# A change to a kernel

A Trainium2 kernel in raw Bass. Each change is traced through the code before it is run; then its result is given, and at the end why.

## The inputs

From the reference program:

~~~python
kernel_name = 'mk_adj_ffn_d1_adj_r2_26b363'
_drawn_inputs = setup_inputs
def setup_inputs(seed: int=0):
    np.random.seed(seed)
    _w = jnp.asarray
    def _rec_inputs():
        import jax
        import jax.numpy as jnp
        _gk = jax.random.key(seed)
        x = -0.0005207 + 1.001 * jax.random.normal(jax.random.fold_in(_gk, 1), (32, 256, 256), jnp.float32)
        _a = jax.random.bernoulli(jax.random.fold_in(_gk, 2), 0.015625, (32, 256, 256))
        adj = _a.astype(jnp.int32)
        return (x, adj)
    x, adj = _rec_inputs()
    def _L0_gnn_setup():
        import jax, jax.numpy as jnp
        import numpy as np
        NEG_INF = -1e+30
        NEG_SLOPE = 0.2
        key = jax.random.key(seed)
        k1, k2, k3, k4, k5 = jax.random.split(key, 5)
        B, N, D, H = (2, 1024, 256, 8)
        k = D // H
        return {'x': jax.random.normal(k1, (B, N, D), dtype=jnp.float32), 'A': jax.random.randint(k2, (B, N, N), 0, 2, dtype=jnp.int32), 'W_proj': jax.random.normal(k3, (D, D), dtype=jnp.float32) * (1.0 / np.sqrt(D)), 'W_att': jax.random.normal(k4, (H, 2 * k), dtype=jnp.float32) * (1.0 / np.sqrt(2 * k)), 'b_att': jax.random.normal(k5, (H,), dtype=jnp.float32) * 0.01}
    _L0_gnn_all = _L0_gnn_setup()
    _L0_gnn_in = {k: v for k, v in _L0_gnn_all.items() if k in ('W_proj', 'W_att', 'b_att')}
    del _L0_gnn_all
    def _L0_ffn_setup():
        import jax, jax.numpy as jnp
        import numpy as np
        B, C, IN_LEN, OUT_LEN, E, TOP_K, N_I = (1, 4096, 256, 256, 8, 2, 16)
        key = jax.random.key(seed)
        ks = jax.random.split(key, 8)
        w = lambda k, shape, sc=0.02: jax.random.normal(k, shape, dtype=jnp.float32) * sc
        return {'x': jax.random.normal(ks[0], (B, C, IN_LEN), dtype=jnp.float32), 'Ins_tk': jax.random.normal(ks[1], (B, N_I, OUT_LEN), dtype=jnp.float32), 'gate_w': w(ks[2], (IN_LEN, E)), 'expert_w': w(ks[3], (E, IN_LEN, OUT_LEN)), 'expert_b': jnp.zeros((E, OUT_LEN), dtype=jnp.float32), 'gamma_w': w(ks[4], (E, OUT_LEN)), 'beta_w': w(ks[5], (E, OUT_LEN, OUT_LEN)), 'rmod_w': w(ks[6], (OUT_LEN, E))}
    _L0_ffn_all = _L0_ffn_setup()
    _L0_ffn_in = {k: v for k, v in _L0_ffn_all.items() if k in ('Ins_tk', 'gate_w', 'expert_w', 'expert_b', 'gamma_w', 'beta_w', 'rmod_w')}
    del _L0_ffn_all
    return {'x': x, 'adj': adj, 'L0_gnn_W_proj': _L0_gnn_in['W_proj'], 'L0_gnn_W_att': _L0_gnn_in['W_att'], 'L0_gnn_b_att': _L0_gnn_in['b_att'], 'L0_ffn_Ins_tk': _L0_ffn_in['Ins_tk'], 'L0_ffn_gate_w': _L0_ffn_in['gate_w'], 'L0_ffn_expert_w': _L0_ffn_in['expert_w'], 'L0_ffn_expert_b': _L0_ffn_in['expert_b'], 'L0_ffn_gamma_w': _L0_ffn_in['gamma_w'], 'L0_ffn_beta_w': _L0_ffn_in['beta_w'], 'L0_ffn_rmod_w': _L0_ffn_in['rmod_w']}
def setup_inputs(seed=0):
    import zlib
    import numpy as np
    out = dict(_drawn_inputs(seed))
    spreads = {'L0_ffn_expert_b': (0.0, 0.8)}
    factors = {'L0_gnn_b_att': 22.269,
     'L0_ffn_Ins_tk': 2.781,
     'L0_ffn_gate_w': 3.451,
     'L0_ffn_expert_w': 8.0,
     'L0_ffn_gamma_w': 8.0,
     'L0_ffn_beta_w': 2.882,
     'L0_ffn_rmod_w': 6.505}
    for name, (base, spread) in spreads.items():
        noise = np.random.default_rng([zlib.crc32(name.encode()), seed]).standard_normal(out[name].shape)
        drawn = base * np.exp(spread * noise) if base else spread * noise
        out[name] = jnp.asarray(drawn.astype(out[name].dtype))
    for name, factor in factors.items():
        out[name] = (out[name] * factor).astype(out[name].dtype)
    return out
~~~

## The kernel

This version passes the check below. Parts that the changes do not touch are left out, as marked.

~~~python
from contextlib import ExitStack
import concourse.bass as bass
from concourse import mybir
F32 = mybir.dt.float32
F32R = mybir.dt.float32r
BF16 = mybir.dt.bfloat16
I32 = mybir.dt.int32
ALU = mybir.AluOpType
ACT = mybir.ActivationFunctionType
AX = mybir.AxisListType
P = 128
EPS = 1e-5
SLOPE = 0.2
# ... lines 14 to 17 left out
RING = 8
PARTS = 3
LAG = 5
def program(nc, x, adj, W_proj, W_att, b_att, ins_tk, gate_w, expert_w, expert_b, gamma_t, beta_w, rmod_w, out):
    G, N, D = x.shape
    H, two_k = W_att.shape
    KH = two_k // 2
    E = gate_w.shape[1]
    NI = ins_tk.shape[1]
    T = N // P
    K = D // P
    HA = 2 * H
# ... lines 30 to 32 left out
    with ExitStack() as ctx:
# ... lines 34 to 39 left out
        x_all = sb("x_all", [P, G, T, D])
# ... lines 41 to 44 left out
        ident = sb("ident", [P, P])
# ... lines 46 to 52 left out
        batt = sb("batt", [P, H])
# ... lines 54 to 82 left out
        stats = sb("stats", [P, T, 6])
        mv = sb("mv", [P, T, 2])
        vare = sb("vare", [P, T])
        mhalf = sb("mhalf", [P, T])
        rstd = sb("rstd", [P, T])
        xn = sb("xn", [P, T, D])
        xTh = sb("xTh", [P, K, T, P], F32R)
        xTl = sb("xTl", [P, K, T, P], F32R)
        stats2 = sb("stats2", [P, T, 6])
        mv2 = sb("mv2", [P, T, 2])
        vare2 = sb("vare2", [P, T])
        rstd2 = sb("rstd2", [P, T])
        xf = sb("xf", [P, T, D])
        fTh = sb("fTh", [P, 2, K, T, P], F32R)
        fTl = sb("fTl", [P, 2, K, T, P], F32R)
        xh1 = sb("xh1", [P, 2, T, H, X1])
        ab = sb("ab", [P, T, HA])
        asrc2 = sb("asrc2", [P, 2, T, H])
        negb = sb("negb", [P, 2, T, H])
        beta2 = sb("beta2", [P, T, H, 2])
        rho = sb("rho", [P, 2, T, H])
        mb = sb("mb", [P, T, T, P], BF16)
        mtn = sb("mtn", [P, 2, T, N], BF16)
        mt = sb("mt", [P, 2, T, N], BF16)
        arow = sb("arow", [H, N])
        xe = sb("xe", [P, T, H, 2, X1])
        xp = sb("xp", [P, 2, T, PARTS, H * 2 * X1], BF16)
        sbc = sb("sbc", [P, 2, D])
        nt = sb("nt", [P, T, H, X1])
        nn = sb("nn", [P, T, H, X1])
        emp = sb("emp", [P, T, 1])
        dsum = sb("dsum", [P, T, H])
        rden = sb("rden", [P, T, H])
        oo = sb("oo", [P, T, D])
# ... lines 117 to 143 left out
        acc2 = sb("acc2", [P, 2, T, D])
        acc = acc2[:, 0]
        yfold = sb("yfold", [P, 2, T, D])
        bT, bX, bS = bank("bT"), bank("bX"), bank("bS")
# ... lines 148 to 165 left out
        s.update(zip(slow_names.split(), (s[n] for n in fast_names.split())))
        assert len(slow_names.split()) <= len(fast_names.split())
        def held(eng, name, value, const=("id_one", 2)):
            if isinstance(value, int):
                eng.wait_ge(s[name], value)
            else:
                register = eng.to_reg(value)
                eng.wait_ge(s[const[0]], const[1])
                eng.wait_ge(s[name], register)
# ... lines 175 to 189 left out
        def _(sp):
            def load_x(g, slot):
                sp.dma_start(x_all[:, slot], x[g].rearrange("(p t) d -> p t d", t=T)).then_inc(s["x_in"], 16)
            def load_adj(g, slot):
                sp.dma_start(adj_ring[:, slot], adj[g].rearrange("(p t) n -> p t n", t=T)).then_inc(s["adj_in"], 16)
            sp.dma_start(Wp[:, :, 0:D], W_proj.rearrange("(k p) o -> p k o", p=P)).then_inc(s["w_in"], 16)
            sp.dma_start(Watt[:, :, :, :].rearrange("p h c k -> p (h c k)"),
                         W_att.rearrange("h k -> (h k)").partition_broadcast(P)).then_inc(s["att_in"], 16)
            sp.dma_start(batt[:, :], b_att.partition_broadcast(P)).then_inc(s["att_in"], 16)
            load_x(0, 0)
            load_adj(0, 0)
            sp.dma_start(insr[:, :], ins_tk[0]).then_inc(s["small_in"], 16)
            sp.dma_start(gate[:, :, :], gate_w.rearrange("(k p) e -> p k e", p=P)).then_inc(s["small_in"], 16)
            sp.dma_start(rmod[:, :, :], rmod_w.rearrange("(k p) e -> p k e", p=P)).then_inc(s["small_in"], 16)
            sp.dma_start(gammaT[:, :, :], gamma_t.rearrange("(k p) e -> p k e", p=P)).then_inc(s["small_in"], 16)
            sp.dma_start(expb[:, :], expert_b).then_inc(s["small_in"], 16)
            for k in range(K):
                sp.dma_start(big[:, k], expert_w[:, k * P:(k + 1) * P].rearrange("e p d -> p e d")).then_inc(s["exp_in"], 16)
            for k in range(K):
                sp.dma_start(beta_sb[:, k], beta_w[:, k * P:(k + 1) * P].rearrange("e p d -> p e d")).then_inc(s["beta_in"], 16)
            def body(par, a, b, r, c, d, f):
                if a is not None and not (isinstance(a, int) and a + 1 == G):
                    sp.wait_ge(s["x_in"], (a + 1) * 16)
                    load_x(a + 1, (a + 1) % RING)
                    sp.wait_ge(s["adj_in"], (a + 1) * 16)
# ... lines 215 to 223 stand in the diff
                        sp.wait_ge(s["bet_mm"], 1)
# ... lines 225 to 230 stand in the diff
            with sp.Else():
                sp.sem_inc(s["out_d"], 16)
                sp.wait_ge(s["bet_mm"], 1)
                for first, last in ((1, AR), (AR, G)):
                    with sp.Fori(first, last) as g:
                        sp.wait_ge(s["x_in"], g * 16)
                        load_x(g, g)
                        sp.wait_ge(s["w_in"], 16)
                        sp.wait_ge(s["adj_in"], g * 16)
                        if first == AR:
                            sp.wait_ge(s["mask1"], (g - AR + 1) * T)
                        load_adj(g, g % AR)
                with sp.Fori(0, G) as g:
                    sp.wait_ge(s["e_acc"], (g + 1) * T * E)
                    sp.dma_start(out[g].rearrange("(p t) d -> p t d", t=T), acc[:, :, :]).then_inc(s["out_d"], 16)
                sp.wait_ge(s["out_d"], (G + 1) * 16)
        @block.gpsimd
        def _(pool):
            pool.memset(ident[:, :], 0.0).then_inc(s["id_zero"], 1)
# ... lines 250 to 263 left out
            pool.affine_select(out=rowsel[:, 0:1], in_=rowsel[:, 0:1], compare_op=ALU.is_gt, fill=0.0, base=2 * E,
                               pattern=[[0, 1]], channel_multiplier=-1).then_inc(s["id_one"], 1)
            pool.affine_select(out=rowsel[:, 1:2], in_=rowsel[:, 1:2], compare_op=ALU.is_ge, fill=0.0, base=-2 * E,
                               pattern=[[0, 1]], channel_multiplier=1).then_inc(s["id_one"], 1)
            pool.wait_ge(s["id_one"], 4)
            pool.tensor_copy(ident16[:, :], ident[:, :]).then_inc(s["eye16"], 1)
            def rsqrt(pre, g, m, v, o):
                held(pool, pre + "_mv", (g + 1) * T)
                pool.tensor_scalar(v[:, :], m[:, :, 1], EPS, 1.0, ALU.add, ALU.mult).then_inc(s[pre + "_var"], 1)
                pool.wait_ge(s[pre + "_var"], g + 1)
                pool.tensor_tensor(o[:, :], v[:, :], mhalf[:, :], ALU.pow).then_inc(s[pre + "_rstd"], 1)
            def fold(t, g, q, n):
                y = ybuf[:, 3 * t:3 * t + 3]
                if n == 0:
                    pool.wait_ge(s["d_act"], g * 6 + (3 if t == 0 else 5))
                    pool.tensor_tensor(y[:, 0], y[:, 0], y[:, 1], ALU.add).then_inc(s["d_pool"], 1)
                if n == 1:
                    pool.wait_ge(s["d_act"], g * 6 + (4 if t == 0 else 6))
                    pool.wait_ge(s["d_pool"], g * 6 + 3 * t + 1)
                    pool.tensor_tensor(y[:, 0], y[:, 0], y[:, 2], ALU.add).then_inc(s["d_pool"], 1)
                    pool.wait_ge(s["d_pool"], g * 6 + 3 * t + 2)
# ... lines 285 to 320 stand in the diff
            with pool.If(fast_path(pool) == 1):
                iterations(pool, body)
            with pool.Else():
                with pool.Fori(0, G) as g:
                    mv_done = pool.to_reg((g + 1) * T)
                    pool.wait_ge(s["id_zero"], 2)
                    pool.wait_ge(s["mv_d"], mv_done)
                    pool.tensor_scalar(vare[:, :], mv[:, :, 1], EPS, None, ALU.add).then_inc(s["vare_d"], 1)
                    pool.wait_ge(s["vare_d"], g + 1)
                    pool.tensor_tensor(rstd[:, :], vare[:, :], mhalf[:, :], ALU.pow).then_inc(s["rstd_d"], 1)
                with pool.Fori(0, G) as g:
# ... lines 332 to 334 left out
                    pool.tensor_scalar(vare[:, :], mv[:, :, 1], EPS, None, ALU.add).then_inc(s["fvare_d"], 1)
                    pool.wait_ge(s["fvare_d"], g + 1)
                    pool.tensor_tensor(rstd[:, :], vare[:, :], mhalf[:, :], ALU.pow).then_inc(s["frstd_d"], 1)
        @block.scalar
        def _(act):
            act.preload_act_table(ACT.Exp)
            def body(par, a, b, r, c, d, f):
                other = 1 - par
                def scaled(k, y):
                    if d is None:
                        return
                    q, t = (k - 1) // T, (k - 1) % T
                    act.wait_ge(s["d_mm"], d * 9 + k + 1)
                    act.wait_ge(s["c_cmb"], d + 1)
                    if not (isinstance(d, int) and d == 0):
                        act.wait_ge(s["d_pool"], (d - 1) * 6 + 3 * (t + 1))
                    for i in range(2):
# ... lines 352 to 402 stand in the diff
                    act.activation(ex[:, :, :].rearrange("p t e -> p (t e)"), lgm[:, :, :].rearrange("p t e -> p (t e)"),
                                   ACT.Exp).then_inc(s["c_ex"], 1)
                scaled(6, 4)
                if c is not None:
                    act.wait_ge(s["c_cT"], c + 1)
                    act.activation(cT3[:, other].rearrange("e t n -> e (t n)"), bS[0:3 * E, 0:N], ACT.Copy).then_inc(s["c_cTs"], 1)
                scaled(8, 5)
            with act.If(fast_path(act) == 1):
                iterations(act, body)
            with act.Else():
                with act.Fori(0, G) as g:
                    act.wait_ge(s["xT_mm"], g + 1)
                    act.activation(xTh[:, :, :, :].rearrange("p k t n -> p (k t n)"), pT[:, :], ACT.Copy).then_inc(s["xTh_d"], 1)
                    act.wait_ge(s["xp_mm"], (g + 1))
                    for t, bk in enumerate((pA, pB)):
                        act.activation(xh[:, t, :], bk[:, 0:D], ACT.Copy).then_inc(s["xh_d"], 1)
                    for n in range(T * H):
                        act.wait_ge(s["l_d"], g * T * H + n + 1)
                        act.activation(prob[:, :], lsc[:, :], ACT.Exp, bias=rmax[:, 3:4], accum_out=psum_row[:, :]).then_inc(s["prob_d"], 1)
                        act.wait_ge(s["pT_mm"], g * T * H + n + 1)
                        act.activation(probT[:, :, :].rearrange("p t n -> p (t n)"), pT[:, 0:N], ACT.Copy).then_inc(s["pT_d"], 1)
# ... lines 424 to 432 left out
        def _(dve):
# ... lines 434 to 494 left out
            def body(par, a, b, r, c, d, f):
                other = 1 - par
                def targets(h):
                    if b is None:
                        return
                    if h == 0:
                        dve.wait_ge(s["abc_in"], (b + 1) * 16)
                        dve.wait_ge(s["a_mneg"], b + 1)
                    for u in range(T):
                        dve.scalar_tensor_tensor(Q[:, other, u, h, :], abc[:, other, h * N:(h + 1) * N],
                                                 negb[:, other, u, h:h + 1], mtn[:, other, u, :], ALU.is_gt, ALU.mult).then_inc(s["b_q"], 1)
                def experts(k, last):
                    if d is None:
                        return
                    q, t = (k - 1) // T, (k - 1) % T
                    dve.wait_ge(s["d_mm"], d * 9 + k + 1)
                    dve.wait_ge(s["d_dve"], d * 3 + 1)
                    dve.scalar_tensor_tensor(acc2[:, par, t, :], bE[k % 3][:, 0:D], cmb2[:, par, t, 2 * q:2 * q + 1],
                                             acc2[:, par, t, :], ALU.mult, ALU.add).then_inc(s["d_link"], 1)
                    dve.wait_ge(s["d_link"], d * 2 + last)
                    dve.scalar_tensor_tensor(acc2[:, par, t, :], bE[k % 3][:, D:2 * D], cmb2[:, par, t, 2 * q + 1:2 * q + 2],
                                             acc2[:, par, t, :], ALU.mult, ALU.add).then_inc(s["d_dve"], 1)
                def row_sums(t):
                    if r is None:
                        return
                    i = r * T + t + 1
                    sums = bR[:, :, 0:H // 2 * 2 * X1].rearrange("p f (h c) -> p f h c", c=2 * X1)
                    halves = nt[:, t].rearrange("p (f h) k -> p f h k", f=2)
                    dve.wait_ge(s["r_mm"], i)
                    dve.wait_ge(s["b_rho"], r + 1)
                    dve.tensor_tensor(halves, sums[:, :, :, 0:X1],
                                      rho[:, par, t, :].rearrange("p (f h) -> p f h", f=2).unsqueeze(3).broadcast_to([P, 2, H // 2, X1]),
                                      ALU.mult).then_inc(s["r_t0"], 1)
                    dve.wait_ge(s["r_t0"], i)
                    dve.tensor_tensor(nn[:, t].rearrange("p (f h) k -> p f h k", f=2), sums[:, :, :, X1:2 * X1], halves,
                                      ALU.subtract).then_inc(s["r_n"], 1)
                def row_weights(t):
                    if r is None:
                        return
                    i = r * T + t + 1
                    dve.wait_ge(s["r_n"], i)
                    dve.tensor_scalar(emp[:, t, :], nn[:, t, 0, KH:X1], 0.0, None, ALU.is_equal).then_inc(s["r_e"], 1)
                    dve.wait_ge(s["r_e"], i)
                    dve.tensor_scalar(dsum[:, t, :], nn[:, t, :, KH], emp[:, t, :], None, ALU.add).then_inc(s["r_ds"], 1)
                    dve.wait_ge(s["r_ds"], i)
                    dve.reciprocal(rden[:, t, :], dsum[:, t, :]).then_inc(s["r_rd"], 1)
                def row_out(t):
                    if r is None:
                        return
                    i = r * T + t + 1
                    dve.wait_ge(s["r_o"], i)
                    dve.wait_ge(s["b_Sb"], r + 1)
                    dve.scalar_tensor_tensor(oo[:, t, :], sbc[:, par, :], emp[:, t, :], oo[:, t, :], ALU.mult, ALU.add).then_inc(s["r_z"], 1)
# ... lines 548 to 619 stand in the diff
                    held(dve, "c_lg", c + 1)
                    for t in range(T):
                        dve.max(m8[:, t, :], lg[:, t, 0:E]).then_inc(s["c_m8"], 1)
# ... lines 623 to 630 stand in the diff
                    dve.wait_ge(s["c_ex"], c + 1)
                    dve.tensor_reduce(exs[:, :], ex[:, :, :], AX.X, ALU.add).then_inc(s["c_sum"], 1)
                    dve.wait_ge(s["c_rep"], (c + 1) * T)
                    dve.tensor_tensor(sel[:, :, :], rep[:, :, 0:E], lg[:, :, 0:E], ALU.not_equal).then_inc(s["c_sel"], 1)
# ... lines 635 to 637 left out
                    dve.tensor_tensor(exsel[:, :, :], ex[:, :, :], sel[:, :, :], ALU.mult).then_inc(s["c_es"], 1)
                    dve.wait_ge(s["c_es"], c + 1)
                    dve.wait_ge(s["c_rec"], c + 1)
                    dve.tensor_tensor(cmb2[:, other], exsel[:, :, :], rex[:, :].unsqueeze(2).broadcast_to([P, T, E]),
                                      ALU.mult).then_inc(s["c_cmb"], 1)
                    dve.wait_ge(s["c_cmb"], c + 1)
                    dve.tensor_copy(c3[:, :, 0, :].bitcast(F32R), cmb2[:, other]).then_inc(s["c_ch"], 1)
# ... lines 645 to 657 stand in the diff
            with dve.If(fast_path(dve) == 1):
                iterations(dve, body)
            with dve.Else():
                expert_parts()
                v_rows()
                with dve.Fori(0, G) as g:
                    dve.wait_ge(s["x_in"], (g + 1) * 16)
                    for t in range(T):
                        dve.bn_stats(stats[:, t, :], x_all[:, g, t, :]).then_inc(s["stats_d"], 1)
                    for t in range(T):
# ... lines 668 to 670 left out
                        dve.bn_aggr(mv[:, t, :], stats[:, t, :]).then_inc(s["mv_d"], 1)
                    dve.wait_ge(s["rstd_d"], g + 1)
                    for t in range(T):
                        dve.tensor_scalar(xn[:, t, :], x_all[:, g, t, :], mv[:, t, 0:1], rstd[:, t:t + 1], ALU.subtract,
                                          ALU.mult).then_inc(s["xn_d"], 1)
                    dve.wait_ge(s["xTh_d"], g + 1)
                    dve.tensor_tensor(xTl[:, :, :, :].rearrange("p k t n -> p (k t n)"), pT[:, :],
                                      xTh[:, :, :, :].rearrange("p k t n -> p (k t n)").bitcast(F32), ALU.subtract).then_inc(s["xTl_d"], 1)
# ... lines 679 to 765 left out
        def _(pe):
# ... lines 767 to 797 left out
            def body(par, a, b, r, c, d, f):
                other = 1 - par
# ... lines 800 to 804 left out
                def chunk(k):
                    if d is None:
                        return
                    freed = {0: ("d_act", 5, 1), 1: ("d_dve", 3, 1), 2: ("d_act", 6, 1), 3: ("d_dve", 1, 0),
                             4: ("d_act", 1, 0), 5: ("d_act", 2, 0), 6: ("d_act", 3, 0), 7: ("d_dve", 2, 0), 8: ("d_act", 4, 0)}
                    name, count, back = freed[k]
                    if not (back and isinstance(d, int) and d == 0):
                        pe.wait_ge(s[name], (d - back) * (3 if name == "d_dve" else 6) + count)
                    if k == 0:
                        if isinstance(d, int) and d == 0:
                            pe.wait_ge(s["v_sb"], 1)
                            pe.wait_ge(s["exp_lo"], 1)
                        held(pe, "c_cTs", d + 1)
                        for t in range(T):
                            mm = pe.matmul(bE[0][:, t * D:(t + 1) * D], cT3[:, par, t, :], V3[:, :], start=True, stop=True)
                    else:
                        q, t = (k - 1) // T, (k - 1) % T
                        if k == 1:
                            pe.wait_ge(s["c_lo"], d + 1)
                        mm = three(bE[k % 3][:, :], lambda j: fTh[:, par, j, t, :], lambda j: fTl[:, par, j, t, :],
                                   lambda j: Weh[:, j, 2 * q:2 * q + 2, :].rearrange("p e d -> p (e d)"),
                                   lambda j: Wel[:, j, 2 * q:2 * q + 2, :].rearrange("p e d -> p (e d)"))
                    mm.then_inc(s["d_mm"], 1)
                def neighbours(t, half):
# ... lines 829 to 833 left out
                    if half == 0 and not (isinstance(r, int) and r * T + t == 0):
                        pe.wait_ge(s["r_n"], r * T + t)
                    for h in range(H // 2 * half, H // 2 * (half + 1)):
                        at = h % (H // 2) * 2 * X1
                        for u in range(T):
                            for i in range(PARTS):
                                pe.matmul(bR[:, half, at:at + 2 * X1], Q[:, par, u, h, t * P:(t + 1) * P],
                                          xp[:, par, u, i, h * 2 * X1:(h + 1) * 2 * X1],
                                          start=at + u + i == 0, stop=False, skip_group_check=True)
                    for u in range(T):
                        for i in range(PARTS):
                            mm = pe.matmul(bR[:, half, 0:H * X1].rearrange("p (h c) -> p h c", c=2 * X1)[:, :, X1:2 * X1],
                                           mt[:, par, u, t * P:(t + 1) * P],
                                           xp[:, par, u, i, half * H * X1:(half + 1) * H * X1].rearrange("p (h c) -> p h c", c=2 * X1)[:, :, X1:2 * X1],
                                           start=False, stop=u == T - 1 and i == PARTS - 1, skip_group_check=True)
                    if half == 1:
                        mm.then_inc(s["r_mm"], 1)
# ... lines 851 to 883 stand in the diff
                    elif not (isinstance(a, int) and a == 0):
                        pe.wait_ge(s["a_row"], a)
                    for u in range(T):
# ... lines 887 to 895 stand in the diff
                        pe.wait_ge(s["c_cTs"], c)
                    if isinstance(c, int) and c == 0:
                        pe.wait_ge(s["gate_lo"], 1)
                    pe.wait_ge(s["c_lo"], c + 1)
# ... lines 900 to 926 stand in the diff
                    held(pe, "c_lTs", c + 1)
# ... lines 928 to 933 stand in the diff
                    held(pe, "c_c3", c + 1)
                    for t in range(T):
                        mm = pe.transpose(bS[0:3 * E, t * P:(t + 1) * P], c3[:, t].rearrange("p a b -> p (a b)"), ident[:, :])
                    mm.then_inc(s["c_cT"], 1)
                chunk(8)
                if isinstance(a, int) and a == 0:
# ... lines 940 to 942 left out
            with pe.Else():
                v_rows()
                pe.wait_ge(s["v_sb"], 1)
                with pe.Fori(0, G) as g:
                    pe.wait_ge(s["xn_d"], (g + 1) * T)
                    for k in range(K):
                        for t in range(T):
                            mm = pe.transpose(pT[:, (k * T + t) * P:(k * T + t + 1) * P], xn[:, t, k * P:(k + 1) * P], ident[:, :])
# ... lines 951 to 1023 left out
~~~

## The check

Each version is built for the chip and then run in the instruction-level simulator with its race detector on. The run must end, and the outputs must be finite and agree with the reference within bounds. A version can fail by a data race, a semaphore race, a deadlock, NaN or inf, wrong values, a read of memory that it has not written, or a refusal by the build. The simulator fills memory that was never written with NaN and refuses most reads of bytes that still belong to an earlier tile.

## Change 1, to the kernel above

~~~diff
--- before.py
+++ after.py
@@ -215,9 +215,6 @@
                     if not isinstance(a, int) or a >= 1:
                         sp.wait_ge(s["a_mb"], a)
                     load_adj(a + 1, 1 - par)
-                if f is not None:
-                    sp.wait_ge(s["f_fin"], f + 1)
-                    sp.dma_start(out[f].rearrange("(p t) d -> p t d", t=T), acc2[:, 1 - par]).then_inc(s["f_out"], 16)
                 if a is not None:
                     sp.wait_ge(s["a_row"], a + 1)
                     if isinstance(a, int) and a == 0:
@@ -225,6 +222,9 @@
                     sp.dma_start(row_dram[par].rearrange("(h i) -> h i", h=H), arow[:, :]).then_inc(s["row_out"], 16)
                     sp.wait_ge(s["row_out"], (a + 1) * 16)
                     sp.dma_start(abc[:, par], row_dram[par].partition_broadcast(P)).then_inc(s["abc_in"], 16)
+                if f is not None:
+                    sp.wait_ge(s["f_fin"], f + 1)
+                    sp.dma_start(out[f].rearrange("(p t) d -> p t d", t=T), acc2[:, 1 - par]).then_inc(s["f_out"], 16)
             with sp.If(fast_path(sp) == 1):
                 iterations(sp, body, G - 2)
                 sp.wait_ge(s["f_out"], G * 16)
@@ -285,36 +285,38 @@
                     pool.tensor_tensor(yfold[:, q, t, :], y[:, 0, 0, :], y[:, 0, 1, :], ALU.add).then_inc(s["d_pool"], 1)
             def body(par, a, b, r, c, d, f):
                 other = 1 - par
-                if a is not None:
-                    rsqrt("a", a, mv, vare, rstd)
-                if c is not None:
-                    rsqrt("c", c, mv2, vare2, rstd2)
-                if f is not None:
-                    fold(1, f, other, 1)
-                if b is not None:
+                xe_t = xe[:, :, :, :, :].rearrange("p t h c k -> p t (h c k)")
+                def weighed():
                     pool.wait_ge(s["a_ev"], (b + 1) * T)
                     pool.wait_ge(s["a_beta"], b + 1)
                     pool.tensor_tensor(xe[:, :, :, :, :].rearrange("p t h c k -> p (t h) c k"),
                                        xh1[:, other].rearrange("p t h k -> p (t h) k").unsqueeze(2).broadcast_to([P, T * H, 2, X1]),
                                        beta2[:, :, :, :].rearrange("p t h c -> p (t h) c").unsqueeze(3).broadcast_to([P, T * H, 2, X1]),
                                        ALU.mult).then_inc(s["b_xe"], 1)
+                def quotient(t):
+                    pool.wait_ge(s["r_rd"], r * T + t + 1)
+                    pool.tensor_tensor(oo[:, t, :].rearrange("p (h k) -> p h k", h=H), nn[:, t, :, 0:KH],
+                                       rden[:, t, :].unsqueeze(2).broadcast_to([P, H, KH]), ALU.mult).then_inc(s["r_o"], 1)
+                if a is not None:
+                    rsqrt("a", a, mv, vare, rstd)
+                if c is not None:
+                    rsqrt("c", c, mv2, vare2, rstd2)
+                if b is not None:
+                    weighed()
+                if f is not None:
+                    fold(1, f, other, 1)
                 if r is not None:
-                    pool.wait_ge(s["r_rd"], r * T + 1)
-                    pool.tensor_tensor(oo[:, 0, :].rearrange("p (h k) -> p h k", h=H), nn[:, 0, :, 0:KH],
-                                       rden[:, 0, :].unsqueeze(2).broadcast_to([P, H, KH]), ALU.mult).then_inc(s["r_o"], 1)
-                xe_t = xe[:, :, :, :, :].rearrange("p t h c k -> p t (h c k)")
+                    quotient(0)
                 if b is not None:
                     pool.wait_ge(s["b_p0"], b + 1)
                     pool.tensor_tensor(xe_t, xe_t, xp[:, other, :, 0, :], ALU.subtract).then_inc(s["b_r"], 1)
                 if d is not None:
                     fold(0, d, par, 0)
-                if r is not None:
-                    pool.wait_ge(s["r_rd"], r * T + 2)
-                    pool.tensor_tensor(oo[:, 1, :].rearrange("p (h k) -> p h k", h=H), nn[:, 1, :, 0:KH],
-                                       rden[:, 1, :].unsqueeze(2).broadcast_to([P, H, KH]), ALU.mult).then_inc(s["r_o"], 1)
                 if b is not None:
                     pool.wait_ge(s["b_p1"], b + 1)
                     pool.tensor_tensor(xp[:, other, :, 2, :], xe_t, xp[:, other, :, 1, :], ALU.subtract).then_inc(s["b_p2"], 1)
+                if r is not None:
+                    quotient(1)
                 if d is not None:
                     fold(0, d, par, 1)
                     fold(1, d, par, 0)
@@ -352,51 +354,53 @@
                         ins = act.activation(ybuf[:, y, i, :], bE[k % 3][:, i * D:(i + 1) * D], ACT.Copy,
                                              scale=cmb2[:, par, t, 2 * q + i:2 * q + i + 1])
                     ins.then_inc(s["d_act"], 1)
-                if a is not None:
-                    act.wait_ge(s["a_xT"], a + 1)
-                    act.activation(xTh[:, :, :, :].rearrange("p k t n -> p (k t n)"), bT[:, :], ACT.Copy).then_inc(s["a_hi"], 1)
+                def evacuate(t):
+                    act.wait_ge(s["a_xp"], a * T + t + 1)
+                    act.activation(xh1[:, par, t, :, 0:KH], bX[:, 0:D].rearrange("p (h k) -> p h k", h=H), ACT.Copy)
+                    act.activation(ab[:, t, :], bX[:, D:D + HA], ACT.Copy).then_inc(s["a_ev"], 1)
+                def part(i, ready):
+                    act.wait_ge(s[ready], b + 1)
+                    act.activation(xp[:, other, :, i, :], xe[:, :, :, :, :].rearrange("p t h c k -> p t (h c k)"),
+                                   ACT.Copy).then_inc(s[f"b_p{i}"], 1)
                 scaled(1, 0)
-                if c is not None:
-                    act.wait_ge(s["c_xT"], c + 1)
-                    act.activation(fTh[:, other].rearrange("p k t n -> p (k t n)"), bT[:, :], ACT.Copy).then_inc(s["c_hi"], 1)
                 if b is not None:
                     act.wait_ge(s["a_neg"], b + 1)
                     act.activation(rho[:, other].rearrange("p t h -> p (t h)"), asrc2[:, other].rearrange("p t h -> p (t h)"),
                                    ACT.Exp, scale=1.0 - SLOPE).then_inc(s["b_rho"], 1)
-                    act.wait_ge(s["b_xe"], b + 1)
-                    act.activation(xp[:, other, :, 0, :], xe[:, :, :, :, :].rearrange("p t h c k -> p t (h c k)"),
-                                   ACT.Copy).then_inc(s["b_p0"], 1)
-                def evacuate(t):
-                    act.wait_ge(s["a_xp"], a * T + t + 1)
-                    act.activation(xh1[:, par, t, :, 0:KH], bX[:, 0:D].rearrange("p (h k) -> p h k", h=H), ACT.Copy)
-                    act.activation(ab[:, t, :], bX[:, D:D + HA], ACT.Copy).then_inc(s["a_ev"], 1)
+                if a is not None:
+                    act.wait_ge(s["a_xT"], a + 1)
+                    act.activation(xTh[:, :, :, :].rearrange("p k t n -> p (k t n)"), bT[:, :], ACT.Copy).then_inc(s["a_hi"], 1)
+                if b is not None:
+                    part(0, "b_xe")
+                scaled(2, 3)
                 if a is not None:
                     evacuate(0)
-                scaled(2, 3)
+                if c is not None:
+                    act.wait_ge(s["c_xT"], c + 1)
+                    act.activation(fTh[:, other].rearrange("p k t n -> p (k t n)"), bT[:, :], ACT.Copy).then_inc(s["c_hi"], 1)
                 if a is not None:
                     act.wait_ge(s["a_mT"], a + 1)
                     act.activation(mtn[:, par].rearrange("p u i -> p (u i)"), bS[:, 0:N].bitcast(BF16), ACT.Copy,
                                    scale=-1.0).then_inc(s["a_mneg"], 1)
+                scaled(3, 1)
+                if a is not None:
                     evacuate(1)
+                if b is not None:
+                    part(1, "b_r")
                 if c is not None:
                     act.wait_ge(s["c_lT"], c + 1)
                     act.activation(lgT[:, :], bS[0:E, 0:N], ACT.Copy).then_inc(s["c_lTs"], 1)
-                scaled(3, 1)
                 if a is not None:
                     act.wait_ge(s["a_ev"], (a + 1) * T)
                     act.activation(beta2[:, :, :, 0], ab[:, :, H:HA], ACT.Exp)
                     act.activation(beta2[:, :, :, 1], ab[:, :, H:HA], ACT.Exp, scale=SLOPE).then_inc(s["a_beta"], 1)
-                if b is not None:
-                    act.wait_ge(s["b_r"], b + 1)
-                    act.activation(xp[:, other, :, 1, :], xe[:, :, :, :, :].rearrange("p t h c k -> p t (h c k)"),
-                                   ACT.Copy).then_inc(s["b_p1"], 1)
-                    act.wait_ge(s["b_S"], b + 1)
-                    act.activation(sbc[:, other, :], bX[:, 0:D], ACT.Copy).then_inc(s["b_Sb"], 1)
-                if a is not None:
                     act.wait_ge(s["a_rT"], a + 1)
                     if not (isinstance(a, int) and a == 0):
                         act.wait_ge(s["row_out"], a * 16)
                     act.activation(arow[:, :], bS[0:H, 0:N], ACT.Copy).then_inc(s["a_row"], 1)
+                if b is not None:
+                    act.wait_ge(s["b_S"], b + 1)
+                    act.activation(sbc[:, other, :], bX[:, 0:D], ACT.Copy).then_inc(s["b_Sb"], 1)
                 scaled(5, 2)
                 if c is not None:
                     act.wait_ge(s["c_lgm"], c + 1)
@@ -548,72 +552,39 @@
                     dve.wait_ge(s["r_z"], i)
                     dve.scalar_tensor_tensor(x_all[:, r % RING, t, :], oo[:, t, :], 0.0, x_all[:, r % RING, t, :], ALU.max,
                                              ALU.add).then_inc(s["r_x1"], 1)
-                if a is not None:
-                    held(dve, "x_in", (a + 1) * 16)
-                    for t in range(T):
-                        dve.bn_stats(stats[:, t, :], x_all[:, a % RING, t, :]).then_inc(s["a_stats"], 1)
-                if c is not None:
-                    held(dve, "r_x1", (c + 1) * T)
-                    for t in range(T):
-                        dve.bn_stats(stats2[:, t, :], x_all[:, c % RING, t, :]).then_inc(s["c_stats"], 1)
-                if a is not None:
-                    held(dve, "a_stats", (a + 1) * T)
-                    for t in range(T):
-                        dve.bn_aggr(mv[:, t, :], stats[:, t, :]).then_inc(s["a_mv"], 1)
-                if c is not None:
-                    held(dve, "c_stats", (c + 1) * T)
-                    for t in range(T):
-                        dve.bn_aggr(mv2[:, t, :], stats2[:, t, :]).then_inc(s["c_mv"], 1)
-                if b is not None:
-                    dve.wait_ge(s["a_mneg"], b + 1)
-                    dve.tensor_scalar(mt[:, other], mtn[:, other], -1.0, None, ALU.mult).then_inc(s["b_mt"], 1)
-                targets(0)
-                if a is not None:
-                    dve.wait_ge(s["a_rstd"], a + 1)
-                    for t in range(T):
-                        dve.tensor_scalar(xn[:, t, :], x_all[:, a % RING, t, :], mv[:, t, 0:1], rstd[:, t:t + 1], ALU.subtract,
-                                          ALU.mult).then_inc(s["a_xn"], 1)
-                if c is not None:
-                    dve.wait_ge(s["c_rstd"], c + 1)
-                    for t in range(T):
-                        dve.tensor_scalar(xf[:, t, :], x_all[:, c % RING, t, :], mv2[:, t, 0:1], rstd2[:, t:t + 1], ALU.subtract,
-                                          ALU.mult).then_inc(s["c_xn"], 1)
-                if a is not None:
+                def statistics(g, ready, rows, st, m, pre):
+                    held(dve, ready, rows)
+                    for t in range(T):
+                        dve.bn_stats(st[:, t, :], x_all[:, g % RING, t, :]).then_inc(s[pre + "_stats"], 1)
+                    held(dve, pre + "_stats", (g + 1) * T)
+                    for t in range(T):
+                        dve.bn_aggr(m[:, t, :], st[:, t, :]).then_inc(s[pre + "_mv"], 1)
+                def normalise(g, to, m, rs, pre):
+                    dve.wait_ge(s[pre + "_rstd"], g + 1)
+                    for t in range(T):
+                        dve.tensor_scalar(to[:, t, :], x_all[:, g % RING, t, :], m[:, t, 0:1], rs[:, t:t + 1], ALU.subtract,
+                                          ALU.mult).then_inc(s[pre + "_xn"], 1)
+                def lower(g, hi, lo, pre):
+                    dve.wait_ge(s[pre + "_hi"], g + 1)
+                    dve.tensor_tensor(lo.rearrange("p k t n -> p (k t n)"), bT[:, :],
+                                      hi.rearrange("p k t n -> p (k t n)").bitcast(F32), ALU.subtract).then_inc(s[pre + "_lo"], 1)
+                def neighbour_mask():
                     dve.wait_ge(s["adj_in"], (a + 1) * 16)
                     for t in range(T):
                         ins = dve.tensor_scalar(mb[:, t], adj_ring[:, par, t, :].rearrange("p (q u) -> p u q", u=T), 0, None, ALU.is_gt)
                     ins.then_inc(s["a_mb"], 1)
-                targets(1)
-                if a is not None:
-                    dve.wait_ge(s["a_hi"], a + 1)
-                    dve.tensor_tensor(xTl[:, :, :, :].rearrange("p k t n -> p (k t n)"), bT[:, :],
-                                      xTh[:, :, :, :].rearrange("p k t n -> p (k t n)").bitcast(F32), ALU.subtract).then_inc(s["a_lo"], 1)
-                if d is not None:
+                def source_terms():
+                    dve.wait_ge(s["a_ev"], (a + 1) * T)
+                    dve.tensor_tensor(asrc2[:, par], ab[:, :, 0:H], batt[:, :].unsqueeze(1).broadcast_to([P, T, H]),
+                                      ALU.add).then_inc(s["a_src"], 1)
+                    dve.tensor_scalar(negb[:, par], ab[:, :, H:HA], -1.0, None, ALU.mult).then_inc(s["a_neg"], 1)
+                def base():
                     dve.wait_ge(s["d_mm"], d * 9 + 1)
                     if not (isinstance(d, int) and d <= 1):
                         dve.wait_ge(s["f_out"], (d - 1) * 16)
                     dve.tensor_tensor(acc2[:, par], bE[0][:, :].rearrange("p (t d) -> p t d", t=T), x_all[:, d % RING],
                                       ALU.add).then_inc(s["d_dve"], 1)
-                targets(2)
-                row_sums(0)
-                if c is not None:
-                    dve.wait_ge(s["c_hi"], c + 1)
-                    dve.tensor_tensor(fTl[:, other].rearrange("p k t n -> p (k t n)"), bT[:, :],
-                                      fTh[:, other].rearrange("p k t n -> p (k t n)").bitcast(F32), ALU.subtract).then_inc(s["c_lo"], 1)
-                row_weights(0)
-                targets(3)
-                row_out(0)
-                if a is not None:
-                    dve.wait_ge(s["a_ev"], (a + 1) * T)
-                    dve.tensor_tensor(asrc2[:, par], ab[:, :, 0:H], batt[:, :].unsqueeze(1).broadcast_to([P, T, H]),
-                                      ALU.add).then_inc(s["a_src"], 1)
-                    dve.tensor_scalar(negb[:, par], ab[:, :, H:HA], -1.0, None, ALU.mult).then_inc(s["a_neg"], 1)
-                targets(4)
-                experts(4, 1)
-                row_sums(1)
-                targets(5)
-                row_weights(1)
-                if c is not None:
+                def best_two():
                     dve.wait_ge(s["c_lb"], c + 1)
                     dve.tensor_tensor(lg[:, :, 0:E], bS[:, 0:T * E].rearrange("p (t e) -> p t e", t=T),
                                       rgam[:, :].unsqueeze(1).broadcast_to([P, T, E]), ALU.add).then_inc(s["c_lg"], 1)
@@ -623,8 +594,7 @@
                     dve.wait_ge(s["c_m8"], (c + 1) * T)
                     dve.tensor_tensor(lgm[:, :, :], lg[:, :, 0:E], m8[:, :, 0:1].broadcast_to([P, T, E]), ALU.subtract).then_inc(s["c_lgm"], 1)
                     dve.tensor_copy(vals[:, :, 0:2], m8[:, :, 0:2]).then_inc(s["c_vals"], 1)
-                targets(6)
-                if c is not None:
+                def combine():
                     held(dve, "c_vals", c + 1)
                     for t in range(T):
                         dve.match_replace(rep[:, t, 0:14], vals[:, t, :], lg[:, t, 0:14], SENTINEL).then_inc(s["c_rep"], 1)
@@ -645,13 +615,51 @@
                     dve.wait_ge(s["c_ch"], c + 1)
                     dve.tensor_tensor(c3[:, :, 1, :], cmb2[:, other], c3[:, :, 0, :], ALU.subtract).then_inc(s["c_cl"], 1)
                     dve.tensor_copy(c3[:, :, 2, :], c3[:, :, 0, :]).then_inc(s["c_c3"], 1)
-                row_out(1)
-                experts(7, 2)
-                targets(7)
+                if a is not None:
+                    statistics(a, "x_in", (a + 1) * 16, stats, mv, "a")
+                if c is not None:
+                    statistics(c, "r_x1", (c + 1) * T, stats2, mv2, "c")
+                if b is not None:
+                    dve.wait_ge(s["a_mneg"], b + 1)
+                    dve.tensor_scalar(mt[:, other], mtn[:, other], -1.0, None, ALU.mult).then_inc(s["b_mt"], 1)
+                if a is not None:
+                    normalise(a, xn, mv, rstd, "a")
+                if c is not None:
+                    normalise(c, xf, mv2, rstd2, "c")
+                if a is not None:
+                    neighbour_mask()
+                targets(0)
+                if d is not None:
+                    base()
+                if a is not None:
+                    lower(a, xTh[:, :, :, :], xTl[:, :, :, :], "a")
+                row_sums(0)
+                row_weights(0)
+                targets(1)
+                if c is not None:
+                    lower(c, fTh[:, other], fTl[:, other], "c")
+                row_out(0)
+                targets(2)
+                if a is not None:
+                    source_terms()
                 if f is not None:
                     dve.wait_ge(s["d_pool"], (f + 1) * 6)
                     dve.wait_ge(s["d_dve"], (f + 1) * 3)
                     dve.tensor_tensor(acc2[:, other], acc2[:, other], yfold[:, other], ALU.add).then_inc(s["f_fin"], 1)
+                targets(3)
+                targets(4)
+                experts(4, 1)
+                row_sums(1)
+                row_weights(1)
+                targets(5)
+                if c is not None:
+                    best_two()
+                targets(6)
+                if c is not None:
+                    combine()
+                row_out(1)
+                experts(7, 2)
+                targets(7)
                 if isinstance(a, int) and a == 0:
                     expert_parts()
                     v_rows()
@@ -851,33 +859,13 @@
                 def projection(t):
                     three(bX[:, 0:D + HA], lambda k: xTh[:, k, t, :], lambda k: xTl[:, k, t, :],
                           lambda k: Wph[:, k, :], lambda k: Wpl[:, k, :]).then_inc(s["a_xp"], 1)
-                if a is not None:
-                    if c is not None and not (isinstance(c, int) and c == 0):
-                        pe.wait_ge(s["c_lo"], c)
-                    pe.wait_ge(s["a_xn"], (a + 1) * T)
+                def turn(to, g, rows, ready, done):
+                    pe.wait_ge(s[ready], (g + 1) * T)
                     for k in range(K):
                         for t in range(T):
-                            mm = pe.transpose(bT[:, (k * T + t) * P:(k * T + t + 1) * P], xn[:, t, k * P:(k + 1) * P], ident[:, :])
-                    mm.then_inc(s["a_xT"], 1)
-                chunk(0)
-                chunk(1)
-                neighbours(0, 0)
-                if c is not None:
-                    if a is not None:
-                        pe.wait_ge(s["a_lo"], a + 1)
-                    pe.wait_ge(s["c_xn"], (c + 1) * T)
-                    for k in range(K):
-                        for t in range(T):
-                            mm = pe.transpose(bT[:, (k * T + t) * P:(k * T + t + 1) * P], xf[:, t, k * P:(k + 1) * P], ident[:, :])
-                    mm.then_inc(s["c_xT"], 1)
-                neighbours(0, 1)
-                if a is not None:
-                    pe.wait_ge(s["a_lo"], a + 1)
-                    if not (isinstance(a, int) and a <= 1):
-                        pe.wait_ge(s["b_Sb"], a - 1)
-                    projection(0)
-                chunk(2)
-                if a is not None:
+                            mm = pe.transpose(to[:, (k * T + t) * P:(k * T + t + 1) * P], rows[:, t, k * P:(k + 1) * P], ident[:, :])
+                    mm.then_inc(s[done], 1)
+                def mask_turned():
                     pe.wait_ge(s["a_mb"], a + 1)
                     if c is not None and not (isinstance(c, int) and c == 0):
                         pe.wait_ge(s["c_cTs"], c)
@@ -887,9 +875,7 @@
                         for t in range(T):
                             mm = pe.transpose(bS[:, 0:N].bitcast(BF16)[:, (u * T + t) * P:(u * T + t + 1) * P], mb[:, t, u, :], ident16[:, :])
                     mm.then_inc(s["a_mT"], 1)
-                    pe.wait_ge(s["a_ev"], a * T + 1)
-                    projection(1)
-                if c is not None:
+                def logits():
                     if a is not None:
                         pe.wait_ge(s["a_mneg"], a + 1)
                     else:
@@ -900,27 +886,51 @@
                     three(bS[0:E, 0:N], lambda k: gateh[:, k, :], lambda k: gatel[:, k, :],
                           lambda k: fTh[:, other, k].rearrange("p t n -> p (t n)"),
                           lambda k: fTl[:, other, k].rearrange("p t n -> p (t n)")).then_inc(s["c_lT"], 1)
-                chunk(3)
-                if b is not None:
+                def source_rows():
+                    pe.wait_ge(s["a_src"], a + 1)
+                    if c is not None:
+                        held(pe, "c_lTs", c + 1)
+                    else:
+                        held(pe, "a_mneg", a + 1)
+                    for t in range(T):
+                        mm = pe.transpose(bS[0:H, t * P:(t + 1) * P], asrc2[:, par, t, :], ident[:, :])
+                    mm.then_inc(s["a_rT"], 1)
+                def node_mean():
                     if a is not None:
                         pe.wait_ge(s["a_ev"], (a + 1) * T)
                     for u in range(T):
                         mm = pe.matmul(bX[:, 0:D].rearrange("p (h k) -> p h k", h=H), mean_w[:, :], xh1[:, other, u, :, 0:KH],
                                        start=u == 0, stop=u == T - 1)
                     mm.then_inc(s["b_S"], 1)
+                chunk(0)
+                chunk(1)
+                neighbours(0, 0)
+                neighbours(0, 1)
+                if a is not None:
+                    if c is not None and not (isinstance(c, int) and c == 0):
+                        pe.wait_ge(s["c_lo"], c)
+                    turn(bT, a, xn, "a_xn", "a_xT")
+                chunk(2)
+                if a is not None:
+                    pe.wait_ge(s["a_lo"], a + 1)
+                    if not (isinstance(a, int) and a <= 1):
+                        pe.wait_ge(s["b_Sb"], a - 1)
+                    projection(0)
+                if c is not None:
+                    turn(bT, c, xf, "c_xn", "c_xT")
+                if a is not None:
+                    mask_turned()
+                chunk(3)
+                if a is not None:
+                    pe.wait_ge(s["a_ev"], a * T + 1)
+                    projection(1)
+                if c is not None:
+                    logits()
                 neighbours(1, 0)
+                if a is not None:
+                    source_rows()
                 chunk(4)
-                if a is not None:
-                    pe.wait_ge(s["a_src"], a + 1)
-                    if c is not None:
-                        held(pe, "c_lTs", c + 1)
-                    else:
-                        held(pe, "a_mneg", a + 1)
-                    for t in range(T):
-                        mm = pe.transpose(bS[0:H, t * P:(t + 1) * P], asrc2[:, par, t, :], ident[:, :])
-                    mm.then_inc(s["a_rT"], 1)
                 neighbours(1, 1)
-                chunk(5)
                 if c is not None:
                     if a is not None:
                         held(pe, "a_row", a + 1)
@@ -928,6 +938,9 @@
                     for t in range(T):
                         mm = pe.transpose(bS[:, t * E:(t + 1) * E], lgT[:, t * P:(t + 1) * P], ident[0:E, 0:E])
                     mm.then_inc(s["c_lb"], 1)
+                if b is not None:
+                    node_mean()
+                chunk(5)
                 chunk(6)
                 chunk(7)
                 if c is not None:
~~~

### Trace

1. The hunks, in order.
 - SP: the `out[f]` store with its `f_fin` wait moves behind the `row_dram`/`abc` traffic.
 - Pool: `weighed()` moves ahead of `fold(1, f, other, 1)`; `quotient(1)` moves behind the `xp[..2..]` subtract. Written: `xe`, `xp`, `oo`, `ybuf`, `yfold`.
 - ACT: `rho` moves ahead of the `xTh` copy and the `fTh` copy goes later. `evacuate`, `scaled(2,3)`, `scaled(3,1)`, `part(1)` and `sbc` are reordered.
 - DVE: blocks become functions. `neighbour_mask`, `base`, the `acc2` final add and most `targets` shift.
 - PE: transposes, projections, logits, source rows and the mean (banks bT, bX, bS) are reordered.
 - No new buffer, semaphore or shape appears, and the operands stay as they were.

2. Stage lags. The scheduling helper `iterations` is left out, but `LAG = 5` and the parities give them. `rho` is written at `other` by b and read at `par` by r; `c` waits for `r_x1` at the very start of a trip; `cmb2` is written at `other` by c and read at `par` by d. In trip i, a=i, b=i-1, r=i-2, c=i-3, d=i-4, f=i-5, and a negative index is None. Hence d is None in trips 0 to 3.

3. SP. Can the later store starve `base()`? In trip i it waits `f_out` at (d-1)*16, that is stores 0 to i-6. Store i-6 is issued in trip i-1, behind a wait for `a_row` of that trip, which needs nothing from trip i. `load_x` reuses the slot of group a-7, whose last read, `base`, precedes the `f_fin` that SP awaited in trip a-1. Closed.

4. PE banks.
 - bT: `turn` for a waits `c_lo` at c. `projection(0)` waits `a_lo` at a+1, which stands ahead of `turn` for c. When a is None there is no a tile in bT.
 - bX: `projection(1)` waits `a_ev` at a*T+1, `node_mean` waits (a+1)*T, and the next `projection(0)` waits `b_Sb` at a-1, the previous trip's mean. Closed.
 - bS: mask, logits (`a_mneg`), source rows (`c_lTs`), logit columns (`a_row`), then `cT` (`c_c3`, behind `best_two`). Each user waits for its predecessor's reader. Closed.

5. Chunks. The `freed` table needs ACT order 1, 2, 3, 5, 6, 8. The new order is `scaled(1,0)`, `(2,3)`, `(3,1)`, `(5,2)`, `(6,4)`, `(8,5)`. Chunk 3 waits d*3+1, which `base()` gives before any expert. `fold(0,d,par,0)` needs `d_act` 6d+3, which is `scaled(3,1)`. The counts agree.

6. Deadlock in a middle trip, say i=10. PE chunks 0 and 1 and `neighbours(0,*)` need only trip 9 results, as far as printed (five lines of `neighbours` are left out).
 - DVE passes `base()` after chunk 0, and `lower` for a after `a_hi`. ACT reaches `a_hi` after `scaled(1,0)` and `rho`.
 - ACT `part(0)` needs `weighed`, which needs trip 9. `scaled(2,3)` needs the Pool fold behind it. `evacuate(0)` needs `projection(0)`, hence `a_lo`, already given.
 - `c_hi`, then `c_lo`, lets logits go. `source_terms` needs `evacuate(1)`, whose predecessors need `a_mT` and chunk 3.
 - `part(1)` needs `b_r`, behind `quotient(0)`, whose `r_rd` comes from `row_weights(0)`, ahead of `lower` for c. `b_S` follows `a_row`, and ACT gives `a_row` before asking for `b_S`.
 No cycle appears.

7. ACT reuse of `xp[:, other]`, `beta2` and `sbc`. `part(0)` still follows the `a_xT` wait, so PE has passed the last `neighbours` of the previous trip. `beta2` is rewritten after `part(0)` has waited `b_xe`. `sbc` is written well after `a_xT`, which needs the current `a_xn`, hence the previous trip's `row_out(1)`. Closed while a exists; later, `scaled(1,0)` carries d's waits.

8. ACT reuse of `rho[:, other]`. What orders the write after the previous trip's reads? Readers are `row_sums(0)` and `row_sums(1)` with `rho[:, par, t, :]`. The writer waits only `act.wait_ge(s["a_neg"], b + 1)`. That increment comes from `source_terms()` of the previous trip, and DVE issues `source_terms()` before `row_sums(1)` of that trip, so `a_neg` does not cover the second read.
 In a middle trip, i=10, `scaled(1, 0)` stands in front and waits `c_cmb` at d+1=7. That is `combine()` for c=6 in trip 9, after `row_sums(1)` on DVE. Ordered.

9. The same in trip 3. Here a=3, b=2, r=1, c=0, d=None. `scaled(1, 0)` returns at once: `if d is None: return`. ACT's next instruction waits `a_neg` at 3 and writes `rho[:, 0]`. The reader at stake is trip 2, r=0, par=0: `row_sums(1)` reads `rho[:, 0, 1, :]`.
 Before the change, ACT first waited `a_xT` at a+1=4. PE's transposes waited `a_xn` at 8, given by DVE in trip 3, after trip 2's `row_sums(1)`. The new order puts that wait behind `rho`.

10. Can a trip 2 wait on ACT stand in for it? In trip 2, c and d are None, so no `c_lgm`, `c_cT` or `d_mm` wait runs. ACT's last waits are `a_rT` at 3, `row_out`, and `b_S` at 2.
 - `b_S` comes from `node_mean()`, after `neighbours(1, 1)`. PE awaited `r_n` at r*T+t=1 there, meaning `row_sums(0)` only. It raises `r_mm` to 2 in `neighbours(1, 1)`, the increment `row_sums(1)` itself waits for, so PE cannot have awaited that read. `node_mean` waits only `a_ev`.
 - `b_r` comes from Pool ahead of `quotient(1)`, so it knows only `quotient(0)`.
 - `row_out` comes from SP after `a_row`, with no later DVE event (f is None).
 No chain reaches `row_sums(1)` of trip 2. The overview page of the Trainium skill states that engines are independent and that unsynchronised access to the same memory is a hazard.

11. Size of the overlap. The write covers all of `rho[:, 0]` ([P, T*H]), the read its t=1 half. After `r_mm`=2, DVE may still be in `targets(3)`, `targets(4)`, while PE runs `node_mean` and ACT copies `sbc` and then writes `rho`. The pair is unordered and needs no unusual index. `b_rho` at r+1=1 protects only the read after the first write, not the overwrite.

12. Forecast. Most of the reordering holds, with no cycle and matching counts. The fault met is write-after-read on `rho[:, 0]` in trip 3, ACT against DVE, during pipeline fill where `scaled(1,0)` is empty. The lack of ordering is certain; wrong values depend on timing. The race detector should report it first.

Verdict before the run: it fails with a data race (chance of passing: 8 in 100).

### Result

The version failed with a data race.

~~~text
RaceCondition: Single-core race (core 0)
WRITE(rho) without proper synchronization with prior op READ(rho) which is DVE instruction #109, but this WRITE is only synchronized with DVE instructions through #104.
Prior Instruction I-1627 : DVE TensorTensor wait:S[b_rho]>=1 out=[dt.float32@nt_set+264:[[528, 128], [1, 264]]] in=[dt.float32@bR_set:[[1024, 128], [512, 2], [66, 4], [1, 33]], dt.float32@rho_set+8:[[32, 128], [1, 8], [0, 33]]] op=AluOpType.mult  update:S[r_t0]++1
Current Instruction I-799 : ACT Activation wait:S[a_neg]>=3 out=[dt.float32@rho_set:[[32, 128], [1, 16]]] in=[dt.float32@asrc2_set:[[32, 128], [1, 16]], 0, 0.8, 0] func=ActivationFunctionType.Exp  update:S[b_rho]++1
~~~

## Trying a fix

Steps 9 and 10 found it: the ACT write under `a_neg` >= 3 is trip 3's, and DVE #109, reading `rho_set+8`, is trip 2's `row_sums(1)`, beyond #104. `r_t0` counts that read; waiting for it keeps `rho` ahead of `xTh`.

~~~diff
--- before.py
+++ after.py
@@ -366,4 +366,6 @@
                 if b is not None:
                     act.wait_ge(s["a_neg"], b + 1)
+                    if not (isinstance(b, int) and b <= 1):
+                        act.wait_ge(s["r_t0"], (b - 1) * T)
                     act.activation(rho[:, other].rearrange("p t h -> p (t h)"), asrc2[:, other].rearrange("p t h -> p (t h)"),
                                    ACT.Exp, scale=1.0 - SLOPE).then_inc(s["b_rho"], 1)
~~~

The previous trip has r = b - 2, so its second `r_t0` increment makes (b - 1) * T, or 2 in trip 3. That DVE read needs nothing from the current ACT trip, and later increments follow DVE's own wait on the counted ones. The new risks are one more computed wait value on ACT and a hidden second race; the other printed buffer reuses appear ordered, so passing is likely. Chance of passing: 85 in 100.

The patched version passed the check.

The run confirms that waiting for `r_t0` at (b - 1) * T closes the `rho` race, and no second fault showed; the patched version was not run on a chip. The patch cures the fault and keeps `rho` ahead of the `xTh` copy. It gives up only the overlap of that write with the previous trip's last read of the half. In middle trips `scaled(1, 0)` already orders the pair. No other printed place needs mending.

## Why change 1 failed

The deciding rule is that of the Trainium skill's overview: engines run in parallel and meet only through semaphores, so a write after another engine's read needs a wait that reaches the read. Before the change the `a_xT` wait, which rests on `a_xn` of the same trip, gave that order. A chip is exposed too: ACT may overwrite `rho` before DVE reads it and give wrong sums (not run).

The trace in hindsight. The forecast was right, by the real cause. Steps 8 to 10 decided it.

Step 10 has one false detail: it places the `r_n` wait at 1 in `neighbours(1, 1)` ("there"). The guard is `half == 0`, so the wait is in `neighbours(1, 0)`; the conclusion stands.

Steps 6 and 10 rest partly on left-out lines of `neighbours`. The patched version, which adds only the `r_t0` wait, settles the deadlock and bank doubts of steps 3 to 7 in the simulator.

To carry over. When a write to a double-buffered tile is moved ahead of another wait on its engine, check which wait covers the last read of that half, and repeat the check in the pipeline-fill trips where stages that carry waits are absent.
